# A change to a kernel

A Trainium2 kernel in raw Bass. Each change is traced through the code before it is run; then its result is given, and at the end why.

## The inputs

The reference program's inputs, by name, type and shape:

~~~text
L0_attn_hidden_states: float32 [2, 2048, 128]
L0_attn_Wq: float32 [128, 128]
L0_attn_bq: float32 [128]
L0_attn_Wk: float32 [128, 128]
L0_attn_bk: float32 [128]
L0_attn_Wv: float32 [128, 128]
L0_attn_bv: float32 [128]
L0_attn_Wo: float32 [128, 128]
L0_attn_bo: float32 [128]
L0_attn_Wtq: float32 [2, 128]
L0_attn_btq: float32 [2]
L0_attn_Wfq: float32 [128, 2]
L0_attn_bfq: float32 [128]
L0_ffn_router_w: float32 [16, 128]
L0_ffn_bias: float32 [16]
L0_ffn_gate_w: float32 [16, 128, 128]
L0_ffn_up_w: float32 [16, 128, 128]
L0_ffn_down_w: float32 [16, 128, 128]
L0_ffn_sh_gate_w: float32 [128, 256]
L0_ffn_sh_up_w: float32 [128, 256]
L0_ffn_sh_down_w: float32 [256, 128]
L0_c: float32 [2, 128]
L0_wmod: float32 [128, 768]
~~~

## The kernel

This version passes the check below. Parts that the changes do not touch are left out, as marked.

~~~python
from contextlib import ExitStack
import numpy as np
import concourse.bass as bass
from concourse import mybir
F32 = mybir.dt.float32
BF16 = mybir.dt.bfloat16
F16 = mybir.dt.float16
U32 = mybir.dt.uint32
ALU = mybir.AluOpType
ACT = mybir.ActivationFunctionType
X = mybir.AxisListType.X
P = 128
NB = 2
N = 2048
BLK = N // P
W = 512
CH = N // W
PER = W // P
E = 16
NS = 2
EX = E + NS
GRP = 4
EPG = E // GRP
TOP = 4
SCALE = 2.5
EPS = 1e-5
NEAR = 0.25
WEDGE = 2.4417243e-4
HUGE = float(2.0 ** 90)
HUGER = float(2.0 ** 110)
FEAT = 27
TINY = 1e-30
QK_UP = 16.0
H_UP = 32.0
W_UP = 64.0
G_UP = 32.0
ROWS = 3
PIECE = EX // 2
STEPS = EX * CH
HELD = 4
STATS = 0
NORM = STATS + CH
QUERIES = 9
POSITIONS = 10
FEATURES = 17
SPREAD = 19
VALUES = {21: (0,), 22: (1,), 23: (2,), 24: (3,)}
BASE = 18
PIECES = 25
CHUNKS_ROW = [i // PER + 1 for i in range(BLK)]
CHUNKS_BEFORE = [sum(CHUNKS_ROW[:i]) for i in range(BLK + 1)]
NCH = CHUNKS_BEFORE[BLK]
CHUNKS = [(i, c) for i in range(BLK) for c in range(CHUNKS_ROW[i])]
EXP_AT = {n + CHUNKS_ROW[i]: n for n, (i, c) in enumerate(CHUNKS)}
TURN_AT = {n + CHUNKS_ROW[i] + 1: n for n, (i, c) in enumerate(CHUNKS)}
RISE_AT = {CHUNKS_BEFORE[i - ROWS + 1] + CHUNKS_ROW[i - ROWS]: i for i in range(ROWS, BLK)}
MEASURES_AT = {0: [2]}
for slot, i in RISE_AT.items():
    for c in range(CHUNKS_ROW[i]):
        MEASURES_AT.setdefault(slot + c, []).append(CHUNKS_BEFORE[i] + c)
PRODUCT_AT = {slot + 1: n for slot, n in TURN_AT.items()}
FINISH_AT = {slot + 1: CHUNKS[n][0] for slot, n in PRODUCT_AT.items() if CHUNKS[n][1] == CHUNKS_ROW[CHUNKS[n][0]] - 1}
SLOTS = max(FINISH_AT) + 1
ROOT_AT = {slot: i // PER for slot, i in FINISH_AT.items() if i % PER == PER - 1}
NORM_AT = {slot + 2: g for slot, g in ROOT_AT.items() if g < CH - 1}
SHIFT_AT = {slot + 1: g for slot, g in NORM_AT.items()}
SPLIT_AT = {slot + 1: g for slot, g in SHIFT_AT.items()}
BASE_PARTS = 3
BASE_AT = {first + every * n: (g, n) for g, first, every in ((1, 0, 1), (2, 8, 2), (3, 20, 2)) for n in range(BASE_PARTS)}
THIRD = PIECE // 3
WEIGHTS_AT = {first + n: (1 + lot, n) for lot, first in enumerate((3, 13, 25)) for n in range(3)}
PROJECTIONS = (((0, 5), (4, 3), (5, 7), (1, 5), (6, 7), (2, 5), (7, 7), (3, 5)),
               tuple((m, m % 2) for m in range(2 * CH)))
LATE_PROJECTIONS = {0: (4, 5), 1: (6,), 2: (7,)}
LATE_VALUES = {0: 1, 1: 2, 2: 3}
EARLY = (0, (CH - 1) * PER)
LAST = ((CH - 1) * PER, BLK)
ROUTE_PARTS = 6
FINE = 2
POOL_FROM = CHUNKS_BEFORE[14]
LOGITS_AT = max(SPLIT_AT) + 1
ROUTE_AT = {SLOTS - 4 - ROUTE_PARTS + n: n for n in range(ROUTE_PARTS)}
COMB_AT = {SLOTS - CH + 1 + n: n for n in range(CH - 1)}
HELD_WEIGHTS = 3
DOWN_PIECE = PER
DOWN_PIECES = -(-EX // DOWN_PIECE)
DOWN_AT = CHUNKS_BEFORE[BLK] + 1
ADDS = E + 1
LATE_STEPS = 5 + ROUTE_PARTS
SPREAD_PARTS = {6 + 4 * n: n for n in range(FINE * ROUTE_PARTS)}
LATE_END = max(SPREAD_PARTS) + 1
class Chain:
    def __init__(self, engine, semaphore):
        self.engine, self.semaphore, self.n = engine, semaphore, 0
    def step(self, instruction):
        instruction.then_inc(self.semaphore, 1)
        self.n += 1
    def settle(self):
        self.engine.wait_ge(self.semaphore, self.n)
def build(nc, hs, Wq, bq, Wk, bk, Wv, bv, Wo, bo, Wtq, btq, Wfq, bfq, router_w, router_b,
          gate_w, up_w, down_w, sh_gate_w, sh_up_w, sh_down_w, cvec, wmod, out):
    ctx = ExitStack()
    shares = nc.dram_tensor("shares", (E, N), F32, kind="Internal").ap()
    with ctx:
        def sb(name, shape, dt=F32):
            return ctx.enter_context(nc.sbuf_tensor(name, shape, dt))
        def sem(name):
            return ctx.enter_context(nc.semaphore(name))
        bank = [ctx.enter_context(nc.psum_tensor(f"bank{i}", [P, W], F32)) for i in range(8)]
# ... lines 110 to 197 left out
        norm_ready = sem("norm_ready"); norm_turned = sem("norm_turned"); h_ready = sem("h_ready")
# ... lines 199 to 206 left out
        spread_ready = [sem(f"spread_ready{n}") for n in range(2)]
        dist_made = sem("dist_made"); dist_used = sem("dist_used")
        scores_made = sem("scores_made"); scores_masked = sem("scores_masked")
        rise_ready = sem("rise_ready")
        dx_ready = sem("dx_ready")
        measure_ready = sem("measure_ready")
        max_ready = sem("max_ready"); probs_ready = sem("probs_ready")
        probs_turned = sem("probs_turned"); turned_copied = sem("turned_copied")
        turned_used = sem("turned_used"); row_ready = sem("row_ready")
        logits_made = sem("logits_made"); sig_ready = sem("sig_ready")
        comb_ready = sem("comb_ready"); comb_turned = sem("comb_turned"); comb_copied = sem("comb_copied")
# ... lines 218 to 222 left out
        hidden_ready = sem("hidden_ready"); silu_weighted = sem("silu_weighted"); act_ready = sem("act_ready")
        y_copied = sem("y_copied"); y_turned = sem("y_turned")
        expert_added = sem("expert_added"); out_ready = sem("out_ready"); stored = sem("stored")
        block = ctx.enter_context(nc.Block())
        def batch_view(t):
            return t.rearrange("b (n p) d -> p (b n) d", p=P)
        def run(first, inputs, attention, step, late, finish=None):
            first()
            for n in range(SLOTS):
                if finish:
                    finish(0, n)
                attention(0, n)
            for s in range(NB * STEPS + 3):
                b, t = divmod(s, STEPS)
                if finish and b + 1 < NB and 0 <= t - PIECES < SLOTS:
                    finish(b + 1, t - PIECES)
                step(s)
                if b < NB and t < (LATE_STEPS if b + 1 < NB else LATE_END):
                    late(b, t)
                if b + 1 < NB:
                    n = t - PIECES
                    if n < 0:
                        inputs(b + 1, t)
                    if 0 <= n < SLOTS:
                        attention(b + 1, n)
        def ring(b, which, n):
            first, second = ((0, 3), (1, 4), (2, 5), (7, 6))[which]
            return bank[second if b == 0 and n % 2 else first]
        def by_pool(b, m):
            return b > 0 or m >= POOL_FROM
        def pooled(b, m):
            return b * NCH + m - POOL_FROM + 1
        def gate_bank(s):
            return bank[((3, 5) if smooth(s) else (3, 2))[s % 2]]
        def up_bank(s):
            return bank[4 if smooth(s) else (4, 5)[s % 2]]
        def adds_before(d):
            n = d - (NB - 1) * STEPS
            return ADDS * (n // EX) + min(n % EX, E)
        def down_bank(s):
            return bank[6 if smooth(s) else adds_before(s) % 2]
        def down_piece(q):
            lot = slice(q * DOWN_PIECE, min((q + 1) * DOWN_PIECE, EX))
            held = dx[:, q % 2, 0:(lot.stop - lot.start) * P].rearrange("p (e d) -> p e d", d=P)
            return lot, held
        def norm_bank(which, g):
            if which == 0:
                return bank[g % 2]
            return bank[7 if g == CH - 1 else 2]
        def value_bank(b, g):
            return bank[(6 if g else 4) if b == 0 else g % 2]
        def root(b, what, g=0):
            if b == 0:
                return {"norm": 1 + g, "unit": CH + 1, "deviation": CH + 2, "mix": CH + 3 + g}[what]
            return 2 * CH + 2 + {"norm": 1, "unit": 2, "deviation": 3, "mix": 4 + g}[what]
        def xn_block(which, g, k):
            return xn[:, (g if which == 0 else g % 2) * PER + k, :]
        def turned_features(n):
            return (frT, flT)[n // 2][:, (n % 2) * 8 * P:(n % 2 + 1) * 8 * P]
        FEAT_BANK = ((2, 0, 1, 6), (2, 0, 1, 2))
        def spread_bank(b, g):
            return bank[(2, 6)[g % 2] if b == 0 else 2]
        def behind(b):
            return 2 if b == 0 else 1
        def smooth(s):
            return s < (NB - 1) * STEPS
        def ends_chunk(s, lag):
            return s >= lag and (s - lag) % EX == EX - 1
        @block.sync
        def _(sp):
            for g in range(CH):
                lot = slice(g * PER, (g + 1) * PER)
                sp.dma_start(x[:, lot, :], batch_view(hs)[:, lot, :]).then_inc(x_loaded[g], 16)
            for dst, src in ((wo, Wo), (wv, Wv), (rw, router_w)):
                sp.dma_start(dst[:, :], src).then_inc(mats_loaded, 16)
            sp.dma_start(wfq[:, :], Wfq).then_inc(cols_loaded, 16)
            for n, src in enumerate((bq, bk, bv, bo, bfq)):
                sp.dma_start(cols[:, n:n + 1], src.rearrange("(d o) -> d o", o=1)).then_inc(cols_loaded, 16)
            for dst, src in ((btq_bc, btq), (rb_bc, router_b)):
                sp.dma_start(dst[:, :], src.rearrange("(o d) -> o d", o=1).broadcast_to([P, dst.shape[1]]))\
                  .then_inc(cols_loaded, 16)
            for n in range(4):
                routed, shared = ((gate_w.rearrange("e d f -> d e f"), sh_gate_w.rearrange("d (s f) -> d s f", s=NS)),
                                  (up_w.rearrange("e d f -> d e f"), sh_up_w.rearrange("d (s f) -> d s f", s=NS))
                                  )[n // 2]
                if n == 2:
                    sp.dma_start(x[:, BLK:, :], batch_view(hs)[:, BLK:NB * BLK, :]).then_inc(next_loaded, 16)
                    sp.dma_start(wd[:, 0:E, :], down_w.rearrange("e f d -> f e d")).then_inc(wd_loaded, 16)
                    sp.dma_start(wd[:, E:EX, :], sh_down_w.rearrange("(s f) d -> f s d", s=NS)).then_inc(wd_loaded, 16)
                if n >= 2:
                    sp.wait_ge(stage_used, n - 1)
                dst = stage[:, n % 2, :, :]
                if n % 2 == 0:
                    sp.dma_start(dst, routed[:, 0:PIECE, :]).then_inc(stage_loaded[0], 16)
                else:
                    sp.dma_start(dst[:, 0:E - PIECE, :], routed[:, PIECE:E, :]).then_inc(stage_loaded[1], 16)
                    sp.dma_start(dst[:, E - PIECE:PIECE, :], shared).then_inc(stage_loaded[1], 16)
            def store_shares(c):
                sp.wait_ge(comb_copied, c + 1)
                sp.dma_start(shares[:, c * W:(c + 1) * W], combT[:, c % 2, :]).then_inc(comb_stored[c], 16)
            def store_result(f):
                if f < (NB - 1) * CH:
                    sp.wait_ge(out_ready, f + 1)
                else:
                    sp.wait_ge(expert_added, ADDS * (f - (NB - 1) * CH + 1))
                sp.dma_start(batch_view(out)[:, f * PER:(f + 1) * PER, :],
                             x[:, f * PER:(f + 1) * PER, :]).then_inc(stored, 16)
# ... lines 330 to 348 left out
        def _(pool):
# ... lines 350 to 387 left out
            def power(dst, src, exponent, count):
                pool.wait_ge(root_asked, count)
                pool.tensor_tensor(dst, src, exponent, ALU.pow).then_inc(root_ready, 1)
            def norm_root(lot, count):
                pool.wait_ge(root_asked, count)
                chain.step(pool.tensor_tensor(rs[:, lot], ve[:, lot], minus_half[:, lot], ALU.pow)); chain.settle()
                pool.tensor_tensor(nmr[:, lot], mneg[:, lot], rs[:, lot], ALU.mult).then_inc(root_ready, 1)
            def split(n, third):
# ... lines 396 to 404 left out
                if third == 2:
                    chain.settle()
                    last.then_inc(stage_used, 1)
                else:
                    chain.step(last)
            def base(b, g, part_of):
# ... lines 411 to 416 left out
                def spread(n):
                    return terms[:, b, n:n + 1, :].broadcast_to([P, PER, P])
                if part_of == 0:
                    chain.step(pool.tensor_tensor(held, held, spread(3), ALU.mult)); chain.settle()
# ... lines 421 to 430 left out
            def measure(b, m):
                i, c = CHUNKS[m]
                w = min(W, (i + 1) * P - c * W)
                pool.wait_ge(dx_ready, pooled(b, m))
                o = row[:, i % ROWS, c * W:c * W + w]
                pool.tensor_tensor(o, o, dx[:, pooled(b, m) % 2, 0:w], ALU.subtract).then_inc(measure_ready, 1)
            def first():
                for g in range(CH):
                    norm_root(slice(g * PER, (g + 1) * PER), root(0, "norm", g))
                for third in range(3):
                    split(0, third)
                power(runit[:, :], nrm[:, :], minus_half[:, :], root(0, "unit"))
                power(sdv[:, :], var[:, :], half[:, :], root(0, "deviation"))
                pool.wait_ge(feat_ready, 1)
                for part_of in range(BASE_PARTS):
                    base(0, 0, part_of)
# ... lines 447 to 459 left out
            def attention(b, n):
                for m in MEASURES_AT.get(n, ()):
                    if by_pool(b, m):
                        measure(b, m)
                if n in ROOT_AT:
                    lot = slice(ROOT_AT[n] * PER, (ROOT_AT[n] + 1) * PER)
                    norm_root(lot, root(b, "mix", ROOT_AT[n]))
                if n in BASE_AT:
                    base(b, *BASE_AT[n])
                if b == 0 and n in WEIGHTS_AT:
                    split(*WEIGHTS_AT[n])
            def weigh(s):
                e = s % EX
                n = E * (s // EX) + e
                if e >= E:
                    return
                pool.wait_ge(hidden_ready, s + 1)
                pool.wait_ge(weight_loaded[n % HELD_WEIGHTS], 16 * (n // HELD_WEIGHTS + 1))
                if s >= 2:
                    pool.wait_ge(act_ready, s - 1)
                pool.tensor_tensor(sw[:, s % 2, :], hid[:, s % 2, :], wb[:, n % HELD_WEIGHTS, :], ALU.mult)\
                    .then_inc(silu_weighted, 1)
            def step(s):
                if s == 0:
                    weigh(0)
                if smooth(s + 1):
                    weigh(s + 1)
                n = s - (NB - 1) * STEPS
                if 0 <= n < STEPS:
                    pool.wait_ge(act_high, n + 1)
                    if n >= HELD:
                        pool.wait_ge(down_made, s - HELD + 1)
                    pool.tensor_tensor(gp[:, n % HELD, 1, :], act_g[:, s % 2, :], gp[:, n % HELD, 0, :], ALU.subtract)\
                        .then_inc(act_split, 1)
            def late(b, t):
                pass
            run(first, inputs, attention, step, late)
        @block.scalar
        def _(act):
# ... lines 499 to 503 left out
            act.activation(sc2[:, :], c2[:, :], ACT.Silu).then_inc(set_act, 1)
            def shift(b, which, g):
                act.wait_ge(norm_turned, 2 * CH * b + which * CH + g + 1)
                src = norm_bank(which, g)
                act.activation(hT[:, g * W:(g + 1) * W], src[:, :], ACT.Identity,
                               bias=md[:, 3 * which, b:b + 1], scale=md[:, 3 * which + 1, b:b + 1])\
                   .then_inc(h_ready, 1)
            def layer_norm(b, which, g):
                act.wait_ge(root_ready, root(b, ("norm", "mix")[which], g))
                if which or b:
                    act.wait_ge(norm_turned, 2 * CH * b + which * CH + g - 1)
                for k in range(PER):
                    i = g * PER + k
                    act.activation(xn_block(which, g, k), x[:, b * BLK + i, :], ACT.Identity,
                                   bias=nmr[:, i:i + 1], scale=rs[:, i:i + 1]).then_inc(norm_ready, 1)
            def rise(b, m):
# ... lines 520 to 522 left out
                if i >= ROWS:
                    act.wait_ge(probs_turned, NCH * b + CHUNKS_BEFORE[i - ROWS] + min(c + 1, CHUNKS_ROW[i - ROWS]))
                act.activation(row[:, i % ROWS, lot], yb[:, lot], ACT.Abs, bias=nyi[:, i:i + 1]).then_inc(rise_ready, 1)
                if by_pool(b, m):
                    if pooled(b, m) > 2:
                        act.wait_ge(measure_ready, pooled(b, m) - 2)
                    act.wait_ge(rise_ready, NCH * b + m + 1)
                    act.activation(dx[:, pooled(b, m) % 2, 0:w], xb[:, lot], ACT.Identity, bias=nxi[:, i:i + 1])\
                       .then_inc(dx_ready, 1)
            def mixture_input(b, g):
                shift(b, 1, g)
                act.wait_ge(h_ready, 2 * CH * b + CH + g + 1)
                if b:
                    act.wait_ge(up_made, STEPS * (b - 1) + EX * (g + 1))
                lot = slice(g * W, (g + 1) * W)
                act.mul(h2[:, 0, lot], hT[:, lot], H_UP).then_inc(mix_high, 1)
            def project_high(b, p):
                m, at = PROJECTIONS[b][p]
                act.wait_ge(q_made, 2 * CH * b + p + 1)
                act.activation((qT, kT)[m // CH][:, 0, m % CH * W:(m % CH + 1) * W], bank[at][:, :],
                               ACT.Identity, bias=colu[:, m // CH:m // CH + 1]).then_inc(high_ready, 1)
            def value(b, g):
                act.wait_ge(v_made, CH * b + g + 1)
                act.copy(v[:, g * PER:(g + 1) * PER, :], value_bank(b, g)[:, :]).then_inc(v_ready, 1)
            def copy_features(b, n):
                act.wait_ge(feat_turned, 4 * b + n + 1)
                act.copy(turned_features(n), bank[FEAT_BANK[b][n]][0:FEAT, :].bitcast(BF16))\
                   .then_inc(feat_copied[0], 1)
            def copy_spread(b, g):
                act.wait_ge(spread_made[1], CH * b + g + 1)
                act.copy(yb[:, g * W:(g + 1) * W], bank[g % 2][:, :]).then_inc(spread_ready[1], 1)
            def first_rises(b):
                for m in range(2):
                    act.wait_ge(spread_ready[m], CH * (b + 1))
                for m in range(2):
                    rise(b, m)
            def first():
                for g in range(CH):
                    layer_norm(0, 0, g)
# ... lines 562 to 599 left out
            def attention(b, n):
                if b == 0 and n in LATE_PROJECTIONS:
                    for p in LATE_PROJECTIONS[n]:
                        project_high(b, p)
                    value(b, LATE_VALUES[n])
                if n in TURN_AT:
                    m = TURN_AT[n]
                    i, g = CHUNKS[m]
                    w = min(W, (i + 1) * P - g * W)
                    act.wait_ge(probs_turned, NCH * b + m + 1)
                    if m >= 2:
                        act.wait_ge(turned_used, NCH * b + m - 1)
                    act.copy(ptr[:, m % 2, 0:w], ring(b, 2, m)[:, 0:w]).then_inc(turned_copied, 1)
                if n in EXP_AT:
                    m = EXP_AT[n]
                    i, c = CHUNKS[m]
                    lot = slice(c * W, min((c + 1) * W, (i + 1) * P))
                    act.wait_ge(max_ready, BLK * b + i + 1)
                    act.activation(row[:, i % ROWS, lot], row[:, i % ROWS, lot], ACT.Exp, bias=nmx[:, i:i + 1],
                                   accum_out=rsum[:, i, c:c + 1]).then_inc(probs_ready, 1)
                for m in MEASURES_AT.get(n, ()):
                    rise(b, m)
                if n in NORM_AT:
                    layer_norm(b, 1, NORM_AT[n])
                if n in SHIFT_AT:
                    mixture_input(b, SHIFT_AT[n])
                if n == LOGITS_AT:
                    sigmoid(b, EARLY, bank[2], 0)
                if 0 <= n - DOWN_AT < DOWN_PIECES and b + 1 == NB:
                    q = n - DOWN_AT
                    lot, held = down_piece(q)
                    act.wait_ge(probs_turned, NCH * b + CHUNKS_BEFORE[BLK - 1])
                    act.wait_ge(wd_scaled, q + 1)
                    act.copy(wd_high[:, lot, :], held).then_inc(wd_high_ready, 1)
            def sigmoid(b, lot, src, n):
                act.wait_ge(logits_made, 2 * b + n + 1)
                act.activation(sig[:, lot[0]:lot[1], :], src[:, 0:(lot[1] - lot[0]) * E], ACT.Tanh,
                               scale=0.5 / (H_UP * W_UP)).then_inc(sig_ready, 1)
            def late(b, t):
                if t == 0:
                    layer_norm(b, 1, CH - 1)
                if t == 1:
                    mixture_input(b, CH - 1)
                if t == 3:
                    sigmoid(b, LAST, bank[7], 1)
            def silu(s):
                act.wait_ge(gate_made, s + 1)
                if s >= 2:
                    if smooth(s - 2):
                        act.wait_ge(hidden_ready, s - 1)
                    else:
                        act.wait_ge(act_ready, s - 1)
                func, half_of = (ACT.Tanh, 0.5) if smooth(s) else (ACT.Silu, 1.0)
                act.activation(sg[:, s % 2, :], gate_bank(s)[:, :], func, scale=half_of / (H_UP * W_UP))\
                   .then_inc(silu_ready, 1)
# ... lines 655 to 677 left out
        def _(pe):
# ... lines 679 to 682 left out
            def modulation(js, dst):
                for n, j in enumerate(js):
                    last = mm(dst[:, NB * n:NB * (n + 1)], wm[:, j * P:(j + 1) * P], sc[:, :], start=True, stop=True)
                return last
            pe.wait_ge(mod_loaded, 32)
            pe.wait_ge(set_dve, 1)
            modulation((0, 1), bank[5]).then_inc(set_pe, 1)
            modulation((2, 3, 4, 5), bank[7])
            def pair(out_bank, weights, data, start=True, stop=True):
                mm(out_bank, weights[0], data[0], start=start, stop=False)
                mm(out_bank, weights[0], data[1], start=False, stop=False)
                return mm(out_bank, weights[1], data[0], start=False, stop=stop)
            def turn_norm(b, which, g):
                if which == 0 and g >= 2:
                    pe.wait_ge(h_ready, 2 * CH * b + g - 1)
                pe.wait_ge(norm_ready, 2 * BLK * b + which * BLK + (g + 1) * PER)
                dst = norm_bank(which, g)
                for k in range(PER):
                    last = pe.transpose(dst[:, k * P:(k + 1) * P], xn_block(which, g, k), ident[:, :])
                last.then_inc(norm_turned, 1)
            def token_positions(b, g):
                pe.wait_ge(h_ready, 2 * CH * b + g + 1)
                for i in range(g * PER, (g + 1) * PER):
                    last = mm(bank[2][:, 2 * i:2 * i + 2], hT[:, i * P:(i + 1) * P], tqT[:, :],
                              start=True, stop=True)
                if g == CH - 1:
                    last.then_inc(pos_ready, 1)
            def sum_parts(b, n):
                pe.wait_ge(part_ready, 2 * b + n + 1)
                src = (part, mpart)[n]
                mm(bank[2][:, 0:src.shape[1]], ones[:, :], src[:, :], start=True, stop=True).then_inc(part_summed, 1)
            def project(b, p):
                m, at = PROJECTIONS[b][p]
                before = [k for k in range(p) if PROJECTIONS[b][k][1] == at]
                if before:
                    pe.wait_ge(q_ready, 2 * CH * b + before[-1] + 1)
                mm(bank[at][:, :], wT[:, m // CH, :], hT[:, m % CH * W:(m % CH + 1) * W],
                   start=True, stop=True).then_inc(q_made, 1)
            def value(b, g):
                if g >= 2:
                    pe.wait_ge(v_ready, CH * b + g - (1 if b else 0))
                for j, i in enumerate(range(g * PER, (g + 1) * PER)):
                    last = mm(value_bank(b, g)[:, j * P:(j + 1) * P], hT[:, i * P:(i + 1) * P], vh[:, b, :],
                              start=True, stop=True)
                last.then_inc(v_made, 1)
            def turn_features(b, n):
                for j in range(8):
                    last = pe.transpose(bank[FEAT_BANK[b][n]][0:FEAT, :].bitcast(BF16)[:, j * P:(j + 1) * P],
                                        (fr, fl)[n // 2][:, (n % 2) * 8 + j, :], identb[:, :])
                last.then_inc(feat_turned, 1)
            def spread(b, g):
                lot = frT[:, g * W:(g + 1) * W]
                if g >= 2:
                    pe.wait_ge(spread_ready[1], CH * b + g - 1)
                mm(bank[g % 2][:, :], sely[:, :], lot, start=True, stop=True).then_inc(spread_made[1], 1)
                back = 2 if b == 0 else 1
                if g >= back:
                    pe.wait_ge(spread_ready[0], CH * b + g - back + 1)
                mm(spread_bank(b, g)[:, :], selx[:, :], lot, start=True, stop=True).then_inc(spread_made[0], 1)
            def spread_columns(n, at):
                mm(bank[at][:, :], ones[:, :], diag[:, n * PER:(n + 1) * PER, :].rearrange("p n d -> p (n d)"),
                   start=True, stop=True).then_inc(cols_made, 1)
            def turn_weights_in():
                pe.wait_ge(mats_loaded, 16 * 6)
                pe.transpose(bank[3][:, 0:2], wtq[:, :], ident[0:2, 0:2])
                for n, w in enumerate((wq, wk, wo)):
                    pe.transpose(bank[6][:, n * P:(n + 1) * P], w[:, :], ident[:, :])
                pe.transpose(bank[3][:, 2:2 + E], rw[:, :], ident[0:E, 0:E]).then_inc(set_pe, 1)
            def first():
                turn_norm(0, 0, 0)
                turn_weights_in()
# ... lines 754 to 793 left out
                if k == POSITIONS + 1:
                    sum_parts(b, 0)
                if k == POSITIONS + 3:
                    sum_parts(b, 1)
                if QUERIES <= k < QUERIES + 2 * CH:
                    project(b, k - QUERIES)
                if k in VALUES:
                    if VALUES[k][0] == 0:
                        pe.wait_ge(spread_ready[1], CH * (b + 1))
                    for g in VALUES[k]:
                        value(b, g)
                if k in (FEATURES, FEATURES + 1):
                    pe.wait_ge(feat_ready, b + 1)
                    for n in (2 * (k - FEATURES), 2 * (k - FEATURES) + 1):
                        if n == 1:
                            pe.wait_ge(q_ready, 2 * CH * b + 2 * CH - 1)
                        if n == 2:
                            pe.wait_ge(q_ready, 2 * CH * (b + 1))
                        if n == 3:
                            pe.wait_ge(feat_copied[0], 2 * b + 1)
                        turn_features(b, n)
                if k in (SPREAD, SPREAD + 1):
                    for m in range(2):
                        pe.wait_ge(feat_copied[m], 2 * (b + 1))
                    for g in (2 * (k - SPREAD), 2 * (k - SPREAD) + 1):
                        spread(b, g)
            def attention(b, n):
                lag = behind(b)
                if n == 0:
                    pe.wait_ge(spread_ready[0], CH * (b + 1))
                    pe.wait_ge(spread_ready[1], CH * (b + 1))
                    if b:
                        pe.wait_ge(v_ready, CH * (b + 1))
                if n == 1 and b == 0:
                    pe.wait_ge(v_ready, 1)
                if n < NCH and b == 0 and CHUNKS[n][1] == 0 and CHUNKS[n][0] % PER == 0:
                    pe.wait_ge(q_ready, 2 * (CHUNKS[n][0] // PER + 1))
                if n < NCH:
                    i, c = CHUNKS[n]
                    w = min(W, (i + 1) * P - c * W)
                    if n >= lag:
                        pe.wait_ge(dist_used, NCH * b + n - lag + 1)
                    d = ring(b, 1, n)
                    diag = c == CHUNKS_ROW[i] - 1
                    last = mm(d[:, 0:w], flT[:, i * P:(i + 1) * P], frT[:, c * W:c * W + w], start=True, stop=not diag)
                    if diag:
                        last = mm(d[:, w - P:w], minus[:, :], causal[:, :], start=False, stop=True)
                    last.then_inc(dist_made, 1)
                    if n >= lag:
                        pe.wait_ge(scores_masked, NCH * b + n - lag + 1)
                    pair(ring(b, 0, n)[:, 0:w], [qT[:, h, i * P:(i + 1) * P] for h in range(2)],
                         [kT[:, h, c * W:c * W + w] for h in range(2)]).then_inc(scores_made, 1)
                if b == 0 and n in LATE_PROJECTIONS:
                    for p in LATE_PROJECTIONS[n]:
                        project(b, p)
                    value(b, LATE_VALUES[n])
                if n in TURN_AT:
                    m = TURN_AT[n]
                    i, g = CHUNKS[m]
                    if b == 0 and m == 1:
                        pe.wait_ge(q_ready, 2 * CH)
                    pe.wait_ge(probs_ready, NCH * b + m + 1)
                    if m >= lag:
                        pe.wait_ge(turned_copied, NCH * b + m - lag + 1)
                    norms, combs = sum(at < n for at in SHIFT_AT), sum(at < n for at in COMB_AT)
                    if norms:
                        pe.wait_ge(h_ready, 2 * CH * b + CH + norms)
                    if n > LOGITS_AT:
                        pe.wait_ge(sig_ready, 2 * b + 1)
                    if combs and b == 0:
                        pe.wait_ge(comb_copied, combs)
                    for k in range(min(PER, i + 1 - g * PER)):
                        j = g * PER + k
                        last = pe.transpose(ring(b, 2, m)[:, k * P:(k + 1) * P],
                                            row[:, i % ROWS, j * P:(j + 1) * P], ident[:, :])
                    last.then_inc(probs_turned, 1)
                if n in PRODUCT_AT:
                    m = PRODUCT_AT[n]
                    i, g = CHUNKS[m]
                    pe.wait_ge(turned_copied, NCH * b + m + 1)
                    if i == 0 and b:
                        pe.wait_ge(comb_copied, CH)
                    if m == 1 and b == 0:
                        pe.wait_ge(v_ready, CH)
                    if g == 0 and i >= lag:
                        pe.wait_ge(row_ready, BLK * b + i - lag + 1)
                    for k in range(min(PER, i + 1 - g * PER)):
                        j = g * PER + k
                        last = mm(ring(b, 3, i)[:, 0:P], ptr[:, m % 2, k * P:(k + 1) * P], v[:, j, :],
                                  start=(j == 0), stop=(j == i))
                    last.then_inc(turned_used, 1)
                if n in SHIFT_AT or n == LOGITS_AT or (n in COMB_AT and b == 0):
                    turned = sum(at <= n for at in TURN_AT)
                    if b == 0 and n in SHIFT_AT and (turned - 1) % 2:
                        turned -= 1
                    pe.wait_ge(turned_copied, NCH * b + turned)
                if n in SHIFT_AT:
                    turn_norm(b, 1, SHIFT_AT[n])
                if n == LOGITS_AT:
                    logits(b, EARLY, bank[2])
                if n in COMB_AT and b == 0:
                    if COMB_AT[n] == 0:
                        pe.wait_ge(comb_ready, 1)
                    else:
                        pe.wait_ge(comb_copied, COMB_AT[n])
                    turn_weights(COMB_AT[n], bank[2])
            def logits(b, lot, dst):
                pe.wait_ge(mix_split, CH * b + lot[1] // PER)
                for i in range(*lot):
                    last = pair(dst[:, (i - lot[0]) * E:(i - lot[0] + 1) * E],
                                [h2[:, h, i * P:(i + 1) * P] for h in range(2)], [rT[:, h, :] for h in range(2)])
                last.then_inc(logits_made, 1)
            def turn_weights(c, dst):
                for k in range(PER):
                    last = pe.transpose(dst[0:E, k * P:(k + 1) * P], comb[:, c * PER + k, :], ident[:, :])
                last.then_inc(comb_turned, 1)
            def late(b, t):
                if t == 1:
                    pe.wait_ge(row_ready, BLK * (b + 1))
                    turn_norm(b, 1, CH - 1)
                if t == 3:
                    logits(b, LAST, bank[7])
                if t == LATE_STEPS - 1 and b == 0:
                    pe.wait_ge(comb_ready, 2)
                    turn_weights(CH - 1, bank[7])
            def step(s):
                b, e, c = s // STEPS, s % EX, s // EX % CH
                data = [h2[:, h, c * W:(c + 1) * W] for h in range(2)]
                if s == 0:
                    pe.wait_ge(scores_masked, NCH)
                    pe.wait_ge(turned_copied, NCH)
                    pe.wait_ge(row_ready, BLK)
                    pe.wait_ge(stage_used, 4)
                    pe.wait_ge(wd_loaded, 32)
                def gate(s):
                    e, c = s % EX, s // EX % CH
                    if e == 0 and c in (0, CH - 1):
                        pe.wait_ge(mix_split, CH * (s // STEPS) + (CH if c else CH - 1))
                    if s == (NB - 1) * STEPS + 1:
                        pe.wait_ge(turned_copied, NB * NCH)
                    elif s >= 2 and smooth(s - 2):
                        pe.wait_ge(hidden_ready, s - 1)
                    elif s >= 2:
                        pe.wait_ge(silu_ready, s - 1)
                    pair(gate_bank(s)[:, :], [wg[:, h, e, :] for h in range(2)],
                         [h2[:, h, c * W:(c + 1) * W] for h in range(2)]).then_inc(gate_made, 1)
# ... lines 940 to 943 left out
                def up():
                    if s and smooth(s - 1):
                        pe.wait_ge(act_ready, s)
                    elif s and smooth(s - 2):
                        pe.wait_ge(hidden_ready, s - 1)
                    elif s:
                        pe.wait_ge(act_ready, s - 1)
                    pair(up_bank(s)[:, :], [wu[:, h, e, :] for h in range(2)], data).then_inc(up_made, 1)
# ... lines 952 to 959 left out
                if s >= 2 and smooth(s - 2):
# ... lines 961 to 964 left out
                    mm(bank[6][:, :], wd[:, d % EX, :], act_g[:, d % 2, :], start=(d % EX == 0),
                       stop=(d % EX == EX - 1)).then_inc(down_made, 1)
                if not smooth(s - 3):
                    d = s - 3
                    n = d - (NB - 1) * STEPS
                    pe.wait_ge(act_split, n + 1)
                    if n == 0:
                        pe.wait_ge(wd_ready, DOWN_PIECES)
                        pe.wait_ge(scores_masked, NB * NCH)
                        pe.wait_ge(dist_used, NB * NCH)
                    if d % EX != E:
                        if adds_before(d) >= 2:
                            pe.wait_ge(expert_added, adds_before(d) - 1)
                        both = (d - 1, d) if d % EX > E else (d,)
                        for k in range(PER):
                            for at in both:
# ... lines 981 to 984 left out
                        last.then_inc(down_made, len(both))
                if s < NB * STEPS and not (ends_chunk(s, 3) and smooth(s - 3)):
                    up()
            run(first, inputs, attention, step, late)
        @block.vector
        def _(dve):
            chain = Chain(dve, dve_step)
            step, settle = chain.step, chain.settle
            def ask_root(lot, answered):
                settle()
                if answered:
                    dve.wait_ge(root_ready, answered)
                step(dve.tensor_scalar(mneg[:, lot], mv[:, lot, 0], -1.0, None, ALU.mult)); settle()
                dve.tensor_scalar(ve[:, lot], mv[:, lot, 1], EPS, None, ALU.add).then_inc(root_asked, 1)
# ... lines 999 to 1013 left out
            def modulation_columns():
                dve.wait_ge(set_pe, 1)
                step(dve.tensor_copy(sc[:, :], bank[7][:, 0:NB])); settle()
                dve.sem_inc(set_dve, 1)
            def norm_columns():
                dve.wait_ge(set_pe, 2)
                step(dve.tensor_copy(md[:, 0:2, :], bank[5][:, 0:2 * NB])); settle()
                step(dve.tensor_scalar(md[:, 1, :], md[:, 1, :], 1.0, None, ALU.add)); settle()
                dve.sem_inc(set_dve, 1)
# ... lines 1023 to 1068 left out
            def value_weights():
                dve.wait_ge(cols_spread, 3)
                for b in range(NB):
                    step(dve.tensor_tensor(vh[:, b, :], bank[4][:, 0:P], spread_cols[:, b, 4, :], ALU.mult))
                settle()
                dve.sem_inc(set_dve, 1)
            def stats(b, i):
                step(dve.bn_stats(st[:, i, :], x[:, b * BLK + i, :])); settle()
                step(dve.bn_aggr(mv[:, i, :], st[:, i, :]))
            def positions(b):
                dve.wait_ge(pos_ready, b + 1)
                step(dve.tensor_tensor(qp[:, :, :], bank[2][:, 0:2 * BLK].rearrange("p (i k) -> p i k", k=2),
                                       btq_bc[:, :].unsqueeze(1).broadcast_to([P, BLK, 2]), ALU.add))
                settle()
                dve.tensor_reduce(part[:, :], qp[:, :, :].rearrange("p i k -> p k i"), X, ALU.add)\
                   .then_inc(part_ready, 1)
                step(dve.tensor_tensor(sq[:, :, :], qp[:, :, :], qp[:, :, :], ALU.mult)); settle()
                step(dve.tensor_tensor(nrm[:, :], sq[:, :, 0], sq[:, :, 1], ALU.add)); settle()
                dve.tensor_scalar(nrm[:, :], nrm[:, :], 1e-24, None, ALU.max).then_inc(root_asked, 1)
# ... lines 1088 to 1114 left out
            def unit_positions(b):
                dve.wait_ge(root_ready, root(b, "unit"))
                if b:
                    dve.wait_ge(base_ready, CH * b)
                dve.tensor_tensor(unit[:, :, :], qp[:, :, :], runit[:, :].unsqueeze(2).broadcast_to([P, BLK, 2]),
                                  ALU.mult).then_inc(unit_ready, 1)
            def threshold(b):
                dve.wait_ge(root_ready, root(b, "deviation"))
                step(dve.tensor_scalar(sdv[:, :], sdv[:, :], 1.25, None, ALU.mult)); settle()
                step(dve.scalar_tensor_tensor(out=thr[:, :], in0=msum[:, 3:4], scalar=2.0 / N, in1=sdv[:, :],
                                              op0=ALU.mult, op1=ALU.add))
                settle()
                step(dve.tensor_scalar(quant[:, :, 4], quant[:, :, 3], thr[:, 0:1], None, ALU.add)); settle()
                step(dve.tensor_copy(parts[:, 0, :, :], quant[:, :, :])); settle()
                step(dve.tensor_tensor(rest[:, :, :], quant[:, :, :], parts[:, 0, :, :], ALU.subtract)); settle()
                step(dve.tensor_copy(parts[:, 1, :, :], rest[:, :, :])); settle()
                step(dve.tensor_tensor(rest[:, :, :], rest[:, :, :], parts[:, 1, :, :], ALU.subtract)); settle()
                step(dve.tensor_copy(parts[:, 2, :, :], rest[:, :, :])); settle()
            def features():
                def by_part(a):
                    return parts[:, :, :, a].rearrange("p s i -> p i s")
# ... lines 1136 to 1147 left out
            def project_low(b, p):
                m, at = PROJECTIONS[b][p]
                q, n, lot = (qT, kT)[m // CH], m // CH, slice(m % CH * W, (m % CH + 1) * W)
                dve.wait_ge(high_ready, 2 * CH * b + p + 1)
                dve.scalar_tensor_tensor(out=q[:, 1, lot], in0=bank[at][:, :], scalar=colu[:, n:n + 1],
                                         in1=q[:, 0, lot], op0=ALU.add, op1=ALU.subtract)\
                   .then_inc(q_ready, 1)
            def copy_features(b, n):
                dve.wait_ge(feat_turned, 4 * b + n + 1)
                dve.tensor_copy(turned_features(n), bank[FEAT_BANK[b][n]][0:FEAT, :].bitcast(BF16))\
                   .then_inc(feat_copied[1], 1)
            def copy_spread(b, g):
                dve.wait_ge(spread_made[0], CH * b + g + 1)
                dve.tensor_copy(xb[:, g * W:(g + 1) * W], spread_bank(b, g)[:, :])\
                   .then_inc(spread_ready[0], 1)
            def first():
                input_stats(0, 0)
                modulation_columns()
# ... lines 1166 to 1210 left out
            def split_input(b, g):
                lot = slice(g * W, (g + 1) * W)
                dve.wait_ge(mix_high, CH * b + g + 1)
                dve.scalar_tensor_tensor(out=h2[:, 1, lot], in0=hT[:, lot], scalar=H_UP, in1=h2[:, 0, lot],
                                         op0=ALU.mult, op1=ALU.subtract).then_inc(mix_split, 1)
            def finish(b, n):
                if n in FINISH_AT:
                    i = FINISH_AT[n]
                    dve.wait_ge(probs_ready, NCH * b + CHUNKS_BEFORE[i + 1])
                    step(dve.tensor_reduce(rinv[:, i:i + 1], rsum[:, i, 0:CHUNKS_ROW[i]], X, ALU.add)); settle()
                    step(dve.reciprocal(rinv[:, i:i + 1], rinv[:, i:i + 1])); settle()
                    dve.wait_ge(turned_used, NCH * b + CHUNKS_BEFORE[i + 1])
                    dve.wait_ge(base_ready, CH * b + i // PER + 1)
                    own = x[:, b * BLK + i, :]
                    dve.scalar_tensor_tensor(out=own, in0=ring(b, 3, i)[:, 0:P], scalar=rinv[:, i:i + 1],
                                             in1=own, op0=ALU.mult, op1=ALU.add).then_inc(row_ready, 1)
            def attention(b, n):
                if n < NCH:
                    i, c = CHUNKS[n]
                    L = (i + 1) * P
                    o = row[:, i % ROWS, :]
                    if by_pool(b, n):
                        dve.wait_ge(measure_ready, pooled(b, n))
                    else:
                        lot = slice(c * W, min((c + 1) * W, L))
                        dve.wait_ge(rise_ready, NCH * b + n + 1)
                        step(dve.scalar_tensor_tensor(out=o[:, lot], in0=xb[:, lot], scalar=nxi[:, i:i + 1],
                                                      in1=o[:, lot], op0=ALU.add, op1=ALU.subtract, reverse1=True))
                        settle()
                    w = min(W, L - c * W)
                    dve.wait_ge(dist_made, NCH * b + n + 1)
                    dve.scalar_tensor_tensor(out=pen[:, n % 2, 0:w], in0=ring(b, 1, n)[:, 0:w], scalar=0.0,
                                             in1=o[:, c * W:c * W + w], op0=ALU.min, op1=ALU.min)\
                       .then_inc(dist_used, 1)
                    dve.wait_ge(dist_used, NCH * b + n + 1)
                    dve.wait_ge(scores_made, NCH * b + n + 1)
                    dve.tensor_tensor_reduce(o[:, c * W:c * W + w], ring(b, 0, n)[:, 0:w], pen[:, n % 2, 0:w],
                                             float(P) ** -0.5 / QK_UP ** 2, -3.0e38, ALU.add, ALU.max,
                                             mx[:, i, c:c + 1]).then_inc(scores_masked, 1)
                    if c == CHUNKS_ROW[i] - 1:
                        dve.wait_ge(scores_masked, NCH * b + n + 1)
                        dve.tensor_reduce(nmx[:, i:i + 1], mx[:, i, 0:c + 1], X, ALU.max, negate=True)\
                           .then_inc(max_ready, 1)
                if n in FINISH_AT:
                    i = FINISH_AT[n]
                    dve.wait_ge(row_ready, BLK * b + i + 1)
                    stats(b, i)
                if b == 0:
                    for p in LATE_PROJECTIONS.get(n, ()):
                        project_low(b, p)
                if n in ROOT_AT:
                    ask_root(slice(ROOT_AT[n] * PER, (ROOT_AT[n] + 1) * PER), root(b, "deviation"))
                if n in SPLIT_AT:
                    split_input(b, SPLIT_AT[n])
                if n in ROUTE_AT:
                    for k in range(FINE):
                        routing(b, EARLY, FINE * ROUTE_AT[n] + k)
                if n in COMB_AT and b == 0:
                    copy_weights(COMB_AT[n], bank[2])
                if b + 1 == NB:
                    q = n - DOWN_AT
                    if 0 <= q < DOWN_PIECES:
                        lot, held = down_piece(q)
                        if q == 0:
                            dve.wait_ge(wd_loaded, 32)
                            dve.wait_ge(measure_ready, pooled(b, NCH - 1))
                        if q >= 2:
                            dve.wait_ge(wd_ready, q - 1)
                        gate = spread_cols[:, b, 5:6, :].broadcast_to([P, lot.stop - lot.start, P])
                        dve.scalar_tensor_tensor(out=held, in0=wd[:, lot, :], scalar=W_UP, in1=gate,
                                                 op0=ALU.mult, op1=ALU.mult).then_inc(wd_scaled, 1)
                    if 0 <= q - 1 < DOWN_PIECES:
                        lot, held = down_piece(q - 1)
                        dve.wait_ge(wd_high_ready, q)
                        dve.tensor_tensor(wd_low[:, lot, :], held, wd_high[:, lot, :], ALU.subtract)\
                           .then_inc(wd_ready, 1)
            def late(b, t):
                if t == 2:
                    split_input(b, CH - 1)
                if 4 <= t < LATE_STEPS - 1 and b + 1 < NB:
                    for n in range(FINE):
                        routing(b, LAST, FINE * (t - 4) + n)
                if t in SPREAD_PARTS and b + 1 == NB:
                    routing(b, LAST, SPREAD_PARTS[t])
                if t == LATE_STEPS - 1 and b == 0:
                    copy_weights(CH - 1, bank[7])
            def copy_weights(c, src):
                dve.wait_ge(comb_turned, c + 1)
                if c >= 2:
                    dve.wait_ge(comb_stored[c - 2], 16)
                dve.tensor_copy(combT[:, c % 2, :], src[0:E, :]).then_inc(comb_copied, 1)
            def routing(b, lot, part_of):
# ... lines 1303 to 1308 left out
                if part_of == 0:
                    dve.wait_ge(sig_ready, 2 * b + (1 if lot == EARLY else 2))
                    step(dve.tensor_scalar(sig_, sig_, 1.0, 0.5, ALU.add, ALU.mult)); settle()
                    step(dve.tensor_tensor(score_, sig_, rb_bc[:, :].unsqueeze(1).broadcast_to([P, count, E]), ALU.add))
# ... lines 1313 to 1374 left out
            def hidden(s):
                dve.wait_ge(silu_ready, s + 1)
                if s >= 2 and (s - 2) % EX < E:
                    dve.wait_ge(silu_weighted, E * ((s - 2) // EX) + (s - 2) % EX + 1)
                elif s >= 2:
                    dve.wait_ge(act_ready, s - 1)
                dve.scalar_tensor_tensor(out=hid[:, s % 2, :], in0=sg[:, s % 2, :], scalar=1.0, in1=gate_bank(s)[:, :],
                                         op0=ALU.add, op1=ALU.mult).then_inc(hidden_ready, 1)
            def output(f):
                dve.wait_ge(y_turned, f + 1)
                o = x[:, f * PER:(f + 1) * PER, :]
                dve.tensor_tensor(o, o, bank[6][:, :].rearrange("p (k d) -> p k d", d=P), ALU.add).then_inc(out_ready, 1)
# ... lines 1387 to 1438 left out
_INS = ["L0_attn_hidden_states", "L0_attn_Wq", "L0_attn_bq", "L0_attn_Wk", "L0_attn_bk", "L0_attn_Wv",
# ... lines 1440 to 1442 left out
def kernel(**inputs):
# ... lines 1444 to 1447 left out
    for name in _INS:
        a = np.ascontiguousarray(inputs[name])
        arrays[f"in_{name}"] = a
        args.append(nc.dram_tensor(f"in_{name}", a.shape, mybir.dt.from_np(a.dtype), kind="ExternalInput").ap())
    args.append(nc.dram_tensor("out_x", (NB, N, P), F32, kind="ExternalOutput").ap())
# ... lines 1453 to 1456 left out
~~~

## The check

Each version is built for the chip and then run in the instruction-level simulator with its race detector on. The run must end, and the outputs must be finite and agree with the reference within bounds. A version can fail by a data race, a semaphore race, a deadlock, NaN or inf, wrong values, a read of memory that it has not written, or a refusal by the build. The simulator fills memory that was never written with NaN and refuses most reads of bytes that still belong to an earlier tile.

## Change 1, to the kernel above

~~~diff
--- before.py
+++ after.py
@@ -247,7 +247,7 @@
                         attention(b + 1, n)
         def ring(b, which, n):
             first, second = ((0, 3), (1, 4), (2, 5), (7, 6))[which]
-            return bank[second if b == 0 and n % 2 else first]
+            return bank[second if b == 0 and n % 2 and which != 2 else first]
         def by_pool(b, m):
             return b > 0 or m >= POOL_FROM
         def pooled(b, m):
@@ -818,7 +818,7 @@
                     for g in (2 * (k - SPREAD), 2 * (k - SPREAD) + 1):
                         spread(b, g)
             def attention(b, n):
-                lag = behind(b)
+                lags = [1 if k == 2 else behind(b) for k in range(4)]
                 if n == 0:
                     pe.wait_ge(spread_ready[0], CH * (b + 1))
                     pe.wait_ge(spread_ready[1], CH * (b + 1))
@@ -831,16 +831,16 @@
                 if n < NCH:
                     i, c = CHUNKS[n]
                     w = min(W, (i + 1) * P - c * W)
-                    if n >= lag:
-                        pe.wait_ge(dist_used, NCH * b + n - lag + 1)
+                    if n >= lags[1]:
+                        pe.wait_ge(dist_used, NCH * b + n - lags[1] + 1)
                     d = ring(b, 1, n)
                     diag = c == CHUNKS_ROW[i] - 1
                     last = mm(d[:, 0:w], flT[:, i * P:(i + 1) * P], frT[:, c * W:c * W + w], start=True, stop=not diag)
                     if diag:
                         last = mm(d[:, w - P:w], minus[:, :], causal[:, :], start=False, stop=True)
                     last.then_inc(dist_made, 1)
-                    if n >= lag:
-                        pe.wait_ge(scores_masked, NCH * b + n - lag + 1)
+                    if n >= lags[0]:
+                        pe.wait_ge(scores_masked, NCH * b + n - lags[0] + 1)
                     pair(ring(b, 0, n)[:, 0:w], [qT[:, h, i * P:(i + 1) * P] for h in range(2)],
                          [kT[:, h, c * W:c * W + w] for h in range(2)]).then_inc(scores_made, 1)
                 if b == 0 and n in LATE_PROJECTIONS:
@@ -853,8 +853,8 @@
                     if b == 0 and m == 1:
                         pe.wait_ge(q_ready, 2 * CH)
                     pe.wait_ge(probs_ready, NCH * b + m + 1)
-                    if m >= lag:
-                        pe.wait_ge(turned_copied, NCH * b + m - lag + 1)
+                    if m >= lags[2]:
+                        pe.wait_ge(turned_copied, NCH * b + m - lags[2] + 1)
                     norms, combs = sum(at < n for at in SHIFT_AT), sum(at < n for at in COMB_AT)
                     if norms:
                         pe.wait_ge(h_ready, 2 * CH * b + CH + norms)
@@ -875,8 +875,8 @@
                         pe.wait_ge(comb_copied, CH)
                     if m == 1 and b == 0:
                         pe.wait_ge(v_ready, CH)
-                    if g == 0 and i >= lag:
-                        pe.wait_ge(row_ready, BLK * b + i - lag + 1)
+                    if g == 0 and i >= lags[3]:
+                        pe.wait_ge(row_ready, BLK * b + i - lags[3] + 1)
                     for k in range(min(PER, i + 1 - g * PER)):
                         j = g * PER + k
                         last = mm(ring(b, 3, i)[:, 0:P], ptr[:, m % 2, k * P:(k + 1) * P], v[:, j, :],
~~~

### Trace

1. The diff, hunk by hunk.
- `ring`: `which != 2` is added, so for b = 0 the transposed-probability ring (which = 2) uses bank[2] for every m, where odd m used bank[5] before. Rings 0, 1 and 3 keep banks (0,3), (1,4) and (7,6).
- `attention` on the tensor engine: `lag` becomes `lags`, with `lags[2]` = 1 and the other entries `behind(b)` (2 for b = 0, 1 for b = 1).
- Distance and score waits use `lags[1]` and `lags[0]`, which keep their old values.
- The transpose wait uses `lags[2]`: `turned_copied` >= NCH*b + m for m >= 1.
- The product wait uses `lags[3]`, value unchanged, on `row_ready`.

2. Slot tables. CHUNKS_ROW is 1 for rows 0-3, 2 for 4-7, 3 for 8-11 and 4 for 12-15. CHUNKS_BEFORE runs 0,1,2,3,4,6,8,10,12,15,18,21,24,28,32,36,40, so NCH = 40. TURN_AT has keys n + r + 1: chunks 0-3 at slots 2-5, chunks 4-11 at 7-14, chunks 12-23 at 16-27, chunks 24-39 at 29-44. Products come one slot later. Rows 3, 7, 11 and 15 finish at 7, 16, 29 and 46, so SLOTS = 47. NORM_AT is {9:0, 18:1, 31:2}, SHIFT_AT is {10:0, 19:1, 32:2}, SPLIT_AT is {11, 20, 33} and LOGITS_AT = 34.

3. Ring 2 against itself, b = 0. Does each transpose wait for the copy of its predecessor in bank[2]? At m = 1 the wait is `turned_copied` >= 1, which is the copy of m = 0. At m = 20 it is >= 20, and at m = 39 it is >= 39. The scalar engine increments once per copy, in m order. The `lags[2]` line closes this part.

4. Can the tighter lag make a cycle? The copy of m - 1 on the scalar engine needs `probs_turned` >= m and `turned_used` >= m - 2, that is, product m - 3. The transpose of m at slot t precedes product m - 1 in the same slot when no gap lies between. Products up to m - 2 were issued in earlier slots, and the transpose of m - 1 was too. So the copy of m - 1 depends on nothing after the transpose of m, as far as these waits go. There is no cycle here.

5. Rings 0, 1 and 3. The values in `lags` at 0, 1 and 3 equal `behind(b)`, and the banks do not move. For b = 1 every entry is 1, as `behind(1)` is. Nothing alters there.

6. Bank[2] has other users during b = 0 attention: `norm_bank(1, g)` returns bank[2] for g = 0, 1, 2, the early logits go to bank[2], and `turn_weights(COMB_AT[n], bank[2])` does as well. Each is preceded by this block:

`turned = sum(at <= n for at in TURN_AT)`
`if b == 0 and n in SHIFT_AT and (turned - 1) % 2: turned -= 1`
`pe.wait_ge(turned_copied, NCH * b + turned)`

The middle line drops the wait for the latest copy when the latest chunk is odd. That exemption fits the old ring, in which odd chunks lay in bank[5]. The diff leaves the line alone. Does any shift slot take it?

7. Slot 10, by hand. Keys at or below 10 are 2,3,4,5,7,8,9,10, so turned = 8. (8 - 1) % 2 = 1, so turned becomes 7. TURN_AT[10] is chunk 7, as 7 + 2 + 1 = 10. The tensor engine's order in slot 10 is then:
- wait `turned_copied` >= 7 (from `lags[2]`), transposes of chunk 7 into bank[2], `probs_turned` goes to 8;
- PRODUCT_AT[10] = 6: wait `turned_copied` >= 7, products of chunk 6 into ring 3;
- the SHIFT_AT block: wait `turned_copied` >= 7, already met;
- `turn_norm(0, 1, 0)`: four transposes into bank[2][:, 0:512].

Chunk 7 belongs to row 5 (chunks 6 and 7), with g = 1, so w = min(512, 768 - 512) = 256. The scalar engine's copy reads bank[2][:, 0:256], which the four norm transposes overwrite.

8. Does another wait in `turn_norm` order it after the copy of chunk 7? It holds `pe.wait_ge(norm_ready, ...)` with 0 + 16 + 4 = 20; the `h_ready` wait is only for which = 0. The `norm_ready` increments up to 20 come from `layer_norm(0, 1, 0)`, which the scalar engine runs in slot 9 (NORM_AT). The copy of chunk 7 comes in slot 10 of that engine, after them. So `norm_ready` = 20 says nothing of that copy.

The remaining waits on the way: `row_ready` for the product's row, `probs_ready` >= 8, and `h_ready` >= CH + norms only if a shift slot lies below n, and at slot 10 there is none. `turned_copied` >= 8 is first required by the transpose of chunk 8 in slot 11. None of these orders the copy before the norm's write.

9. The other side: does the scalar engine copy early of its own accord? `act.copy(ptr[:, 7 % 2, 0:w], ring(b, 2, 7)[:, 0:w])` waits for `probs_turned` >= 8 and `turned_used` >= 6. It becomes able to start just when the tensor engine goes on to product 6 and the norm transposes. The write and the read are on two engines with separate instruction streams and no semaphore between them. The Trainium skill on PSUM states that a tensor-engine write and a scalar-engine access to one bank and quadrant at once raise a collision, with no arbitration. All 128 partitions are in play on both sides. This is a fault in the ordering itself, whatever the timing.

10. The other shift slots. At n = 19 the keys at or below 19 number 4 + 8 + 4 = 16, so turned becomes 15 while chunk 15 (15 + 4 = 19) is transposed into bank[2] in that same slot. At n = 32 the count is 4 + 8 + 12 + 4 = 28, becoming 27, and chunk 27 (27 + 5 = 32) is the one in bank[2]. All three shifts of batch 0 meet the same gap.

11. Logits and combination weights. At n = 34 the slot is not in SHIFT_AT, so the whole count is waited for. COMB slots 44 to 46 likewise. The reverse direction, a later transpose over the norm's result, is held by `h_ready` >= 2*CH*b + CH + norms for n past the shift slot. These close.

12. Legality. No operand changes shape or dtype, and bank[2] is already the even chunks' target. Freed bank[5] gains no new user in the printed lines, and the `q_ready` wait at m = 1 is only stricter than needed. The bodies left out (`add_expert`, `inputs`, `mix`, part of `step` and others) do not sit between the instructions of slot 10.

13. Weighing. The earliest fault is in slot 10 of batch 0: `turn_norm(0, 1, 0)` may overwrite bank[2] while the scalar engine has yet to read chunk 7 from it, because the parity exemption still assumes bank[5]. It is unordered on every schedule. Wrong probabilities could follow from it, but the race detector should meet the unordered pair first. The forecast is a data race on PSUM bank 2.

Verdict before the run: it fails with a data race (chance of passing: 3 in 100).

### Result

The version failed with a data race.

~~~text
PsumBankConflict: PSUM bank conflict (core 0): PE WRITE(bank2) and the earlier Activation READ(bank2) both use PSUM bank 2, partitions 0-31, and nothing orders them: the earlier instruction is Activation instruction #80 and engine PE is only synchronized with Activation instructions through #79.
Prior Instruction I-1236 : ACT TensorCopy wait:S[turned_used]>=6 out=[dt.float32@ptr_set+512:[[1024, 128], [1, 256]]] in=[dt.float32@bank2_set:[[512, 128], [1, 256]]]  update:S[turned_copied]++1
Current Instruction I-2996 :  PE Matmult wait:S[norm_ready]>=20 out=[dt.float32@bank2_set:[[512, 128], [1, 128]]] in=[dt.float32@ident_set:[[128, 128], [1, 128]], dt.float32@xn_set:[[2048, 128], [1, 128]]] start_tensor_calc=True stop_tensor_calc=True is_transpose=True tile_size=(128, 128) tile_position=(0, 0) 
~~~

## Trying a fix

Step 7 found this fault: I-1236 is the slot 10 copy of chunk 7, and I-2996 is the norm transpose waiting only for `norm_ready` >= 20. Removing the parity exemption supplies `turned_copied` >= 8, 16 and 28 at slots 10, 19 and 32, while ring 2 stays in bank 2.

~~~diff
--- before.py
+++ after.py
@@ -885,6 +885,4 @@
                 if n in SHIFT_AT or n == LOGITS_AT or (n in COMB_AT and b == 0):
                     turned = sum(at <= n for at in TURN_AT)
-                    if b == 0 and n in SHIFT_AT and (turned - 1) % 2:
-                        turned -= 1
                     pe.wait_ge(turned_copied, NCH * b + turned)
                 if n in SHIFT_AT:
~~~

Each norm now follows the copy of the latest chunk. The new risk is a cycle, but the scalar engine makes that copy first in its slot, and at slot 10 it needs only `probs_turned` >= 8 and `turned_used` >= 6, both signalled earlier on the tensor engine. Slots 19 and 32 have the same shape. Logits and combination weights already wait for the whole count. What remains is a bank 2 user in left-out lines. Chance of passing: 93 in 100.

The patched version passed the check.

The run confirms the forecast on the simulator: the conflict is gone and the fuller waits made no deadlock; the patched version was not run on a chip. The patch cures the fault and keeps ring 2 in bank[2]. It gives up the overlap of batch 0's norm transposes at slots 10, 19 and 32 with the copy of the latest chunk. By the code, skipping the latest copy only where `ring(b, 2, turned - 1)` is not bank[2] would give the same waits; that form was not run.

## Why change 1 failed

The rule comes from the code: before the norm transposes write bank[2], the tensor engine must have waited for the scalar copy of every chunk transposed into bank[2] before them. Before the change, an odd latest chunk sat in bank[5], so `turned -= 1` skipped only a copy from another bank.

A chip could give wrong results: the PSUM page of the Trainium skill says a TensorE write and a ScalarE read of one bank and quadrant at once are not arbitrated, and the transpose can also overwrite probabilities not yet copied.

The trace in hindsight. The forecast before the first run was right. Step 6 found the exemption, step 7 decided the case and step 8 ruled out the other waits. Step 8 has one false phrase: "`row_ready` for the product's row". The product of chunk 6, row 5, waits for 5 - 2 + 1 = 4, which is row 3, the previous user of its ring-3 bank; the conclusion stands. Its list of remaining waits also leaves out `dist_used` >= 9 and `scores_masked` >= 9 of slot 10; both stand before the transposes of chunk 7, so neither can follow that chunk's copy. The counts 16 to 15 and 28 to 27 in step 10 recount correctly. The failing run stopped at slot 10, so it did not show the same gap at slots 19 and 32; the patched version waits for the whole count at all three.

To carry over. When a PSUM ring drops from two banks to one, recheck every wait outside the ring that skips a use by parity, not only the ring's own lag, and test it in each slot where another user writes the bank that remains.
